# A change to a kernel

A Trainium2 kernel in raw Bass. Each change is traced through the code before it is run; then its result is given, and at the end why.

## The inputs

From the reference program:

~~~python
kernel_name = 'mk_seq_postln_d1_jaxref_r8_6734e9'
~~~

The reference program's inputs, by name, type and shape:

~~~text
L0_attn_x: float32 [8, 256, 128]
L0_attn_Wq: float32 [128, 128]
L0_attn_bq: float32 [128]
L0_attn_Wk: float32 [128, 8]
L0_attn_bk: float32 [8]
L0_attn_Wv: float32 [128, 8]
L0_attn_bv: float32 [8]
L0_attn_Wo: float32 [128, 128]
L0_attn_bo: float32 [128]
L0_ffn_g1: float32 [128]
L0_ffn_g2: float32 [128]
L0_ffn_wq: float32 [128, 1024]
L0_ffn_wk: float32 [128, 256]
L0_ffn_wv: float32 [128, 256]
L0_ffn_wo: float32 [1024, 128]
L0_ffn_router_w: float32 [128, 8]
L0_ffn_router_b: float32 [8]
L0_ffn_w1: float32 [8, 128, 256]
L0_ffn_w2: float32 [8, 128, 256]
L0_ffn_w3: float32 [8, 256, 128]
~~~

## The kernel

This version passes the check below. Parts that the changes do not touch are left out, as marked.

~~~python
from contextlib import ExitStack
import numpy as np
import concourse.bass as bass
from concourse import mybir
F32 = mybir.dt.float32
F32R = mybir.dt.float32r
BF16 = mybir.dt.bfloat16
ALU = mybir.AluOpType
ACT = mybir.ActivationFunctionType
AX = mybir.AxisListType
P = 128
NB, T, C = 8, 256, 128
NT = T // P
NTILES = NB * NT
H = 16
DA = C // H
DB = 64
HKV = 4
G = H // HKV
E, HID = 8, 256
CAP = NB * T // E
EPS_LN, EPS_RMS = 1e-5, 1e-6
NEG = -1e30
NG = 512
QA = DA * (H + 1)
QB = (H + HKV) * DB
DIAG0, OFF, DIAG1 = 0, 1, 2
BLOCKS = {DIAG0: (0, 0), OFF: (0, 1), DIAG1: (1, 1)}
CHUNKS = [(DIAG0, 0), (DIAG0, 1), (OFF, 0), (DIAG1, 0), (OFF, 1), (DIAG1, 1)]
KINDS_A = [DIAG0, OFF, DIAG1]
CHUNKS_A = [(kind, half) for kind in KINDS_A for half in range(2)]
NCH = len(CHUNKS)
PM_A = [("P", "xT")] + [("M", f"m{i}") for i in range(6)] + [("P", "qkv")] \
# ... lines 34 to 43 stand in the diff
FULL = 1
class Ring:
    def __init__(self, order, before=0):
        assert len(order) % 2 == 0
        self.order, self.before = order, before
    def active(self, step):
        return [use for stage, use in self.order if 0 <= step + AHEAD[stage] < NB]
    def stages(self, step):
        return {x for x, a in AHEAD.items() if not isinstance(step, int) or 0 <= step + a < NB}
    def index(self, step, use):
        at = step if isinstance(step, int) else FULL
        ahead = self.before + sum(len(self.active(i)) for i in range(-2, at))
        return ahead + self.active(at).index(use), 0 if isinstance(step, int) else step - FULL
    def bank(self, step, use):
        return self.index(step, use)[0] % 2
    def full(self, step, use):
        fixed, more = self.index(step, use)
        return more * len(self.order) + (fixed + 1)
    def freed(self, step, use):
        fixed, more = self.index(step, use)
        return more * (len(self.order) // 2) + fixed // 2
    def total(self):
        return self.before + NB * len(self.order)
RING_PM_A, RING_ST_A = Ring(PM_A), Ring(ST_A)
RING_PM_B, RING_ST_B = Ring(PM_B, RING_PM_A.total()), Ring(ST_B, RING_ST_A.total())
def consts():
    pos = np.arange(T, dtype=np.float32).reshape(NT, P)
    def freq(d, n):
        return (np.float32(1.0) / np.float32(10000.0) ** (np.arange(0, d, 2, dtype=np.float32) / np.float32(d)))
    fa = freq(DA, DA // 2)
    ang = pos[:, :, None] * fa[None, None, :]
    ca = np.concatenate([np.cos(ang), -np.cos(ang)], -1)
# ... lines 76 to 108 left out
def build(nc, x, Wq, bq, Wk, bk, Wv, bv, Wo, bo, g1, g2, wq, wk, wv, wo, router_w, router_b,
          w1, w2, w3, cf, cb, out):
    with ExitStack() as ctx:
# ... lines 112 to 153 left out
        xT = [sb(f"xT{u}", [P, T]) for u in range(2)]
# ... lines 155 to 242 left out
        pm_full, st_full = sem("pm_full"), sem("st_full")
# ... lines 244 to 246 left out
        probs = sem("probs")
# ... lines 248 to 253 left out
        v_in = sem("v_in")
# ... lines 255 to 276 left out
        def emptied(eng, ring, step, use, back=0):
            free = pm_free if ring in (RING_PM_A, RING_PM_B) else st_free
# ... lines 279 to 296 left out
        def _(sp):
# ... lines 298 to 308 left out
            def row_of_max(ring, s):
                emptied(sp, ring, s, "nmT")
# ... lines 311 to 313 left out
            def step_a(s, u, on):
                for t in range(NT) if "M" in on else ():
# ... lines 316 to 319 left out
            def step_b(s, u, on):
# ... lines 321 to 329 left out
                if "M" in on:
                    row_of_max(RING_PM_B, s)
                if "S" in on:
                    emptied(sp, RING_ST_B, s, "sm1")
# ... lines 334 to 349 left out
        def _(pool):
# ... lines 351 to 379 left out
                        nc.gpsimd.tensor_copy(qz[:, :, :, DA * i:DA * (i + 1)], high[:, :, 0:H, :])
                    places = kz[:, :, :].rearrange("p t (a r) -> p t a r", a=4)
                    one, hi_k = (x[:, :, H:, :].broadcast_to([P, NT, 4, DA]) for x in (both, high))
                    for i in (0, 2):
                        nc.gpsimd.tensor_copy(places[:, :, :, DA * i:DA * (i + 1)], hi_k)
                    nc.gpsimd.tensor_tensor(places[:, :, :, DA:2 * DA], one, hi_k, ALU.subtract).then_inc(kz_in, 1)
            pipeline(pool, step_a)
            def step_b(s, u, on):
                n, m = s + 2, s - 1
                if "P" in on:
                    if some(n - 1):
                        pool.wait_ge(xn_in, n - 1)
                    nc.gpsimd.tensor_copy(xs[u][:, :, :], tiles(x1_all, n)).then_inc(xs_in, 1)
                if "T" in on and not draining(s):
                    pool.wait_ge(b_dma, 32 * s)
                    if "P" in on:
                        pool.wait_ge(xs_in, NB + n + 1)
                    else:
                        pool.wait_ge(v_in, NB)
                        pool.wait_ge(xfa_in, m)
                    for k in range(HKV // 2):
                        ins = nc.gpsimd.tensor_tensor(
                            oT[:, k], pvb[1 - u][:, k, :, :].rearrange("p t (g c) -> p t g c", g=G), oT[:, k], ALU.mult)
                    ins.then_inc(oT_in, 1)
                    pool.wait_ge(oT_in, 1 + s)
                def add_rotary(t):
                    for i in range(3):
                        emptied(pool, RING_PM_B, s, f"qkv{t}{i}")
                        w = 512 if i < 2 else HKV * DB
                        part = qkr[:, t, 512 * i:512 * i + w]
                        nc.gpsimd.tensor_tensor(part, part, prod[:, (3 * t + i) % 2, 0:w], ALU.add) \
                            .then_inc(add_in, 1)
# ... lines 412 to 419 stand in the diff
                    emptied(pool, RING_ST_B, s, "xfT")
                    nc.gpsimd.tensor_copy(xfT_all[:, bass.ds(m * T, T)], xfT[:, :]).then_inc(xfa_in, 1)
                if "P" in on:
                    nc.gpsimd.tensor_copy(vb[u][:, :, :, :].rearrange("p t k d -> p t (k d)"), qkr[:, :, QB:]) \
                        .then_inc(v_in, 1)
            pool.wait_ge(x1_in, NB)
            for u in range(2):
                nc.gpsimd.memset(kdiag[u][:, :, :, :].bitcast(F32), 0.0).then_inc(zeroed, 1)
            pipeline(pool, step_b)
            for e in range(0, E, 2):
                for w in range(2):
                    pool.wait_ge(wh_in, e + (w + 1))
                    nc.gpsimd.tensor_tensor(w12l[:, w, e:e + 2, :], (w1s, w2s)[w][:, e:e + 2, :],
                                            w12h[:, w, e:e + 2, :].bitcast(F32), ALU.subtract).then_inc(wl_in, 1)
        @block.tensor
        def _(pe):
            def pm(ring, s, use):
                b, f = ring.bank(s, use), ring.freed(s, use)
                if some(f):
                    pe.wait_ge(pm_free[b], f)
                return ps_pm[:, b, :]
            def st(ring, s, use):
                b, f = ring.bank(s, use), ring.freed(s, use)
                if some(f):
                    pe.wait_ge(st_free[b], f)
                return ps_o[:, b, :]
            def mask_rows(ring, s, i):
                o = pm(ring, s, f"m{i}")
                heads = 4 if i < 4 else 2
                o = o.rearrange("p (h k) -> p h k", h=heads)
                nc.tensor.matmul(o[:, :, P * (i >= 4):], ident_b, qmask.unsqueeze(1).broadcast_to([P, heads, P]),
                                 start=True, stop=False, skip_group_check=True)
                return o
            def max_rows(ring, s):
                o = pm(ring, s, "nmT")
                emptied(pe, ring, s, "m11")
                nc.tensor.transpose(o[0:NT * H, 0:P], rmax[:, :], ident).then_inc(pm_full, 1)
            def max_rows_a(s, t):
                if "M" in RING_PM_A.stages(s):
# ... lines 459 to 461 left out
                    nc.tensor.transpose(o[0:H, 0:P], rmax[:, H * t:H * (t + 1)], ident).then_inc(pm_full, 1)
            def turn_x(ring, s, src):
                o = pm(ring, s, "xT")
                for t in range(NT):
                    mm = nc.tensor.transpose(o[:, P * t:P * (t + 1)], src[:, t, :], ident)
                mm.then_inc(pm_full, 1)
# ... lines 468 to 470 left out
            def step_a(s, u, on):
                n = s + 2
                def project_out():
                    if "T" in on:
                        for t in range(NT):
# ... lines 476 to 481 left out
                            nc.tensor.matmul(o[:, 0:C], first_row[:, :], boa[:, :],
                                             start=False, stop=True).then_inc(st_full, 1)
                def scores(c):
                    if "S" in on:
                        kind = KINDS_A[c]
                        kt, qt = BLOCKS[kind]
                        need = s * NCH + 2 * c
                        if some(need):
                            pe.wait_ge(probs, need)
                        pe.wait_ge(r_dma[qt], 16 * (s + 1))
                        o = [ps_st[:, a // 2, a % 2, :].rearrange("p (h t) -> p h t", h=4) for a in range(4)]
                        for a in range(4) if kind != OFF else ():
                            nc.tensor.matmul(o[a], ident_b, kmask.unsqueeze(1).broadcast_to([P, 4, P]),
                                             start=True, stop=False)
                        for a in range(4):
                            rows = slice(RG * a, RG * a + NROW + 1)
                            mm = nc.tensor.matmul(o[a], kta[u][rows, a, P * kt:P * (kt + 1)],
                                                  qta[u][rows, :, P * qt:P * (qt + 1)],
                                                  start=kind == OFF, stop=True, tile_position=(RG * a, 0))
                            if a % 2:
                                mm.then_inc(sc_full, 1)
                def values(qt):
                    if "S" in on:
# ... lines 505 to 512 left out
                        mm.then_inc(st_full, 1)
                def turn_values():
                    for t in range(NT) if "T" in on else ():
# ... lines 516 to 521 left out
                        mm.then_inc(st_full, 1)
                def turn_out():
                    for t in range(NT) if "T" in on else ():
# ... lines 525 to 528 left out
                        nc.tensor.transpose(o[:, 0:P], oa_tok[:, t, :, :].rearrange("p h d -> p (h d)"), ident) \
                            .then_inc(st_full, 1)
                def project():
                    if "P" in on:
                        o = pm(RING_PM_A, s, "qkv")
                        emptied(pe, RING_PM_A, s, "xT")
                        k = QA + DA
                        for t in range(NT):
                            nc.tensor.matmul(o[:, k * t:k * (t + 1)], xT[u][:, P * t:P * (t + 1)], wa[:, :],
                                             start=True, stop=False)
                            mm = nc.tensor.matmul(o[:, k * t:k * (t + 1)], first_row[:, :], ba[:, :],
                                                  start=False, stop=True)
                        mm.then_inc(pm_full, 1)
                def turn_qk():
                    if "P" in on:
                        pe.wait_ge(kz_in, n + 1)
                        for t in range(NT):
                            o = pm(RING_PM_A, s, f"qT{t}")
                            for b in range(4):
                                mm = nc.tensor.transpose(o[:, P * b:P * (b + 1)],
                                                         qz[:, t, 4 * b:4 * b + 4, :].rearrange("p h r -> p (h r)"), ident)
                            mm.then_inc(pm_full, 1)
                        for t in range(NT):
                            o = pm(RING_PM_A, s, f"kT{t}")
                            for a in range(4):
                                mm = nc.tensor.transpose(o[:, P * a:P * (a + 1)], kz[:, t, P * a:P * (a + 1)], ident)
                            mm.then_inc(pm_full, 1)
                def maxima(lo, hi):
                    if "M" in on:
                        if lo == 0:
                            emptied(pe, RING_PM_A, s, "kT0", 1)
                            emptied(pe, RING_PM_A, s, "kT1", 1)
                        for i in range(lo, hi):
                            o = mask_rows(RING_PM_A, s, i)
                            q, k = (qta[1 - u][:, i, 0:P], kta[1 - u][:, :, 0:P]) if i < 4 else \
                                (qta[1 - u][:, (i - 4) // 2, P:], kta[1 - u][:, 2 * (i % 2):2 * (i % 2) + 2, :])
                            nc.tensor.matmul(o, q, k, start=False, stop=True, skip_group_check=True) \
                                .then_inc(pm_full, 1)
# ... lines 567 to 569 left out
                scores(0)
                maxima(0, 2)
                turn_values()
                maxima(2, 4)
                if "S" in on:
                    pe.wait_ge(va_in, s + 1)
                values(0)
                scores(1)
                maxima(4, 6)
                project()
                maxima(6, 8)
                max_rows_a(s, 0)
                turn_out()
                scores(2)
                maxima(8, 10)
                project_out()
                maxima(10, 12)
                max_rows_a(s, 1)
                turn_qk()
                values(1)
            pipeline(pe, step_a)
            def step_b(s, u, on):
                n = s + 2
                def scores(c):
                    if "S" in on:
                        kind, half = CHUNKS[c]
                        kt, qt = BLOCKS[kind]
                        pe.wait_ge(probs, (s + NB) * NCH + (c - 1))
                        kk, qq = slice(P * kt, P * (kt + 1)), slice(P * qt, P * (qt + 1))
                        o = [ps_st[:, c % 2, b, :].rearrange("p (h t) -> p h t", h=G) for b in range(2)]
                        for b in range(2):
                            hk = 2 * half + b
                            nc.tensor.matmul(o[b], top_row if kind == OFF else add_row,
                                             nrow[:, G * hk:G * (hk + 1), qq], start=True, stop=False)
                        for kl, ql in ((False, False), (True, False), (False, True)):
                            for b in range(2):
                                rows = slice(DB * b, DB * (b + 1))
                                k = klo[u][rows, half, kk] if kl else kdiag[u][rows, half, b, kk]
                                q = (qlo if ql else qhi)[u][rows, half::2, qq]
                                mm = nc.tensor.matmul(o[b], k, q, start=False, stop=ql, tile_position=(DB * b, 0))
                        mm.then_inc(sc_full, 1)
                def maxima(lo, hi):
                    if "M" in on:
                        for i in range(lo, hi):
                            o = mask_rows(RING_PM_B, s, i)
                            if i < 4:
                                for j in range(2):
                                    mm = nc.tensor.matmul(o[:, 2 * j:2 * j + 2, :], qhi[1 - u][:, 2 * i + j, 0:P],
                                                          kdiag[1 - u][:, j, :, 0:P], start=False, stop=j == 1,
                                                          skip_group_check=True)
                            else:
                                mm = nc.tensor.matmul(o, qhi[1 - u][:, i - 4, P:], kdiag[1 - u][:, i % 2, :, :],
                                                      start=False, stop=True, skip_group_check=True)
                            mm.then_inc(pm_full, 1)
                def values(i):
                    if "S" in on:
                        qt, pair = i // 2, i % 2
                        o = st(RING_ST_B, s, f"pv{i}")
# ... lines 628 to 635 left out
                        mm.then_inc(st_full, 1)
                def weights(qt):
                    if "S" in on:
                        o = st(RING_ST_B, s, f"sm{qt}")
# ... lines 640 to 645 left out
                        mm.then_inc(st_full, 1)
                def project(t):
                    if "P" in on:
                        if t == 0:
                            emptied(pe, RING_PM_B, s, "xT")
                        for i in range(3):
                            o = pm(RING_PM_B, s, f"qkv{t}{i}")
                            nc.tensor.matmul(o, xT[u][:, P * t:P * (t + 1)], wqkv[:, 512 * i:512 * (i + 1)],
                                             start=True, stop=True).then_inc(pm_full, 1)
                def turn_qk(t):
                    for i in range(3) if "P" in on else ():
                        o = pm(RING_PM_B, s, f"qkT{t}{i}")
                        pe.wait_ge(add_in, 6 * n + (3 * t + i + 1))
                        for j in range(4 if i < 2 else 2):
                            mm = nc.tensor.transpose(o[:, P * j:P * (j + 1)],
                                                     qkr[:, t, 512 * i + P * j:512 * i + P * (j + 1)], ident)
                        mm.then_inc(pm_full, 1)
                def project_out():
                    for t in range(NT) if "T" in on else ():
                        o = st(RING_ST_B, s, f"wo{t}")
                        if t == 0:
                            pe.wait_ge(oT_in, 1 + s)
                        for j in range(H // 2):
                            mm = nc.tensor.matmul(o[:, 0:C], oT[:, j % 2, t, j // 2, :], wob[:, j, :],
                                                  start=j == 0, stop=j == H // 2 - 1)
                        mm.then_inc(st_full, 1)
                if "S" in on:
                    pe.wait_ge(n_dma, 32 * (s + 1))
                scores(0)
                maxima(0, 2)
                scores(1)
                maxima(2, 4)
                if "S" in on:
                    pe.wait_ge(v_in, s + 1)
                values(0)
                if "P" in on:
                    pe.wait_ge(xn_in, n + 1)
                    turn_x(RING_PM_B, s, xn)
                scores(2)
# ... lines 685 to 702 stand in the diff
                    o = st(RING_ST_B, s, "xfT")
                    pe.wait_ge(xf_in, s)
# ... lines 705 to 711 stand in the diff
                    for t in range(NT):
                        nc.tensor.matmul(o[:, E * t:E * (t + 1)], xfT[:, P * t:P * (t + 1)], rw[:, :],
                                         start=True, stop=False)
# ... lines 715 to 721 stand in the diff
                pe.wait_ge(oh_in, 1)
                o = ps_o[:, 0, 0:2 * NTILES * E].rearrange("p (k t e) -> p k t e", k=2, t=NTILES)
                nc.tensor.matmul(o, tri, oh_b[:, :, :, :], start=True, stop=False, skip_group_check=True)
                for i in range(NTILES - 1):
                    mm = nc.tensor.matmul(o[:, :, i + 1:, :], cbt[:, CB_ONES:CB_ONES + P],
                                          oh_b[:, :, i, :].unsqueeze(2).broadcast_to([P, 2, NTILES - 1 - i, E]),
                                          start=False, stop=i == NTILES - 2, skip_group_check=True)
                mm.then_inc(cnt_in, 1)
            def group(j):
                pe.wait_ge(xgl_in, j + 1)
                def up(e):
                    for k in range(HK):
                        i = HK * e + k
                        need = j * (E * HK) + (i - 1)
                        if some(need):
                            pe.wait_ge(prod_e, need)
                        for w in range(2):
                            pe.wait_ge(wl_in, 2 * (e // 2) + (w + 1))
                            wh, wl = w12h[:, w, e, P * k:P * (k + 1)], w12l[:, w, e, P * k:P * (k + 1)]
                            nc.tensor.matmul(ps_st[:, i % 2, w, :], wh, xgh, start=True, stop=False)
                            nc.tensor.matmul(ps_st[:, i % 2, w, :], wh, xgl, start=False, stop=False)
                            mm = nc.tensor.matmul(ps_st[:, i % 2, w, :], wl, xgh, start=False, stop=True)
                        mm.then_inc(up_full, 1)
                def down(e):
                    pe.wait_ge(hid_in, j * (E * HK) + HK * (e + 1))
                    need = j * E + (e - 1)
                    if some(need):
                        pe.wait_ge(acc_in, need)
                    for t in range(GT):
                        for k in range(HK):
                            mm = nc.tensor.matmul(ps_pm[:, e % 2, C * t:C * (t + 1)], hid[:, e % 2, k, P * t:P * (t + 1)],
# ... lines 753 to 764 left out
        def _(dve):
# ... lines 766 to 782 left out
            def reduce_rows(ring, s, lo, hi, heads_of):
                for i in range(lo, hi):
                    b = ring.bank(s, f"m{i}")
                    dve.wait_ge(pm_full, ring.full(s, f"m{i}"))
                    nc.vector.tensor_reduce(heads_of(i), ps_pm[:, b, :].rearrange("p (h k) -> p h k", h=4 if i < 4 else 2),
                                            AX.X, ALU.max).then_inc(pm_free[b], 1)
            def step_a(s, u, on):
# ... lines 790 to 793 left out
                def maxima(lo, hi):
                    if "M" in on:
                        reduce_rows(RING_PM_A, s, lo, hi, heads)
                def rotate():
                    if "P" not in on:
                        return
                    b = RING_PM_A.bank(s, "qkv")
                    dve.wait_ge(pm_full, RING_PM_A.full(s, "qkv"))
                    if some(n):
                        dve.wait_ge(kz_in, n)
                    def heads(ap, lo, hi):
                        return ap[:, :, 0:QA].rearrange("p t (h d) -> p t h d", d=DA)[:, :, :, lo:hi]
                    def tab(k, lo, hi):
                        return rot_a[:, k, :, lo:hi].unsqueeze(2).broadcast_to([P, NT, HA, hi - lo])
                    src = ps_pm[:, b, 0:NT * (QA + DA)].rearrange("p (t k) -> p t k", t=NT)
                    m1, m2 = (prod[:, i, 0:NT * QA].rearrange("p (t k) -> p t k", t=NT) for i in range(2))
                    half = DA // 2
                    nc.vector.tensor_tensor(heads(m1, 0, DA), heads(src, 0, DA), tab(0, 0, DA), ALU.mult)
                    nc.vector.tensor_tensor(heads(m2, 0, half), heads(src, half, DA), tab(1, 0, half), ALU.mult)
                    nc.vector.tensor_tensor(heads(m2, half, DA), heads(src, 0, half), tab(1, half, DA), ALU.mult) \
                        .then_inc(prod_in, 1)
                    nc.vector.tensor_copy(qkr[:, :, QA:QA + DA], src[:, :, QA:]).then_inc(pm_free[b], 1)
                    dve.wait_ge(prod_in, n + 1)
                    nc.vector.tensor_tensor(qkr[:, :, 0:QA], m1, m2, ALU.add).then_inc(rot_in, 1)
                    dve.wait_ge(rot_in, n + 1)
                    nc.vector.tensor_copy(hr[:, :, :], qkr[:, :, 0:QA]).then_inc(chain_k, 1)
                def split():
                    if "P" not in on:
                        return
                    if "S" in on:
                        dve.wait_ge(st_full, RING_ST_A.full(s, "pv1"))
                    nc.vector.tensor_copy(va[u][:, :, 0:DA], qkr[:, :, QA:QA + DA]).then_inc(va_in, 1)
                def normalise():
                    for t in range(NT) if "T" in on else ():
                        b = RING_ST_A.bank(s, f"tv{t}")
                        dve.wait_ge(st_full, RING_ST_A.full(s, f"tv{t}"))
# ... lines 830 to 835 left out
                def residual():
# ... lines 837 to 840 left out
                    for t in range(NT):
                        b = RING_ST_A.bank(s, f"wo{t}")
                        dve.wait_ge(st_full, RING_ST_A.full(s, f"wo{t}"))
# ... lines 844 to 863 left out
                maxima(0, 2)
                normalise()
                maxima(2, 6)
                rotate()
                maxima(6, 10)
                residual()
                maxima(10, 12)
                layernorm()
                split()
            pipeline(dve, step_a)
            def step_b(s, u, on):
# ... lines 875 to 878 left out
                def maxima(lo, hi):
                    if "M" in on:
                        reduce_rows(RING_PM_B, s, lo, hi, heads)
                def rotate(t):
                    for i in range(3) if "P" in on else ():
                        b = RING_PM_B.bank(s, f"qkv{t}{i}")
                        dve.wait_ge(pm_full, RING_PM_B.full(s, f"qkv{t}{i}"))
                        at = 6 * n + (3 * t + i)
                        if some(at - 1):
                            dve.wait_ge(add_in, at - 1)
                        w, nh = (512, 8) if i < 2 else (HKV * DB, HKV)
                        half = DB // 2
                        def heads(ap, lo, hi):
                            return ap.rearrange("p (h d) -> p h d", h=nh)[:, :, lo:hi]
                        def tab(k, lo, hi):
                            return rot_b[:, k, t, lo:hi].unsqueeze(1).broadcast_to([P, nh, hi - lo])
                        src, m2 = ps_pm[:, b, 0:w], prod[:, (3 * t + i) % 2, 0:w]
                        if i == 2:
                            nc.vector.tensor_copy(qkr[:, t, QB:], ps_pm[:, b, w:])
                        nc.vector.tensor_tensor(heads(qkr[:, t, 512 * i:512 * i + w], 0, DB), heads(src, 0, DB),
                                                tab(0, 0, DB), ALU.mult)
                        nc.vector.tensor_tensor(heads(m2, 0, half), heads(src, half, DB), tab(1, 0, half), ALU.mult)
                        nc.vector.tensor_tensor(heads(m2, half, DB), heads(src, 0, half), tab(1, half, DB),
                                                ALU.mult).then_inc(pm_free[b], 1)
                def split(t):
                    for i in range(3) if "P" in on else ():
                        b = RING_PM_B.bank(s, f"qkT{t}{i}")
                        dve.wait_ge(hi_in, 6 * n + (3 * t + i + 1))
                        cols = slice(P * t, P * (t + 1))
                        src = ps_pm[:, b, :].rearrange("p (j t) -> p j t", j=4)
                        if i < 2:
                            ins = nc.vector.tensor_tensor(qlo[u][:, 4 * i:4 * i + 4, cols], src,
                                                          qhi[u][:, 4 * i:4 * i + 4, cols].bitcast(F32), ALU.subtract)
                        else:
                            for k in range(2):
                                half = slice(DB * k, DB * (k + 1))
                                ins = nc.vector.tensor_tensor(klo[u][half, :, cols], src[half, 0:2],
                                                              kdiag[u][half, :, k, cols].bitcast(F32), ALU.subtract)
                        ins.then_inc(pm_free[b], 1)
                if "P" in on:
                    dve.wait_ge(xs_in, NB + n + 1)
                    mean_square(xs[u], root_p, chain_p, CHAIN_B * n, var_p)
                maxima(0, 2)
                if "T" in on:
                    dve.wait_ge(s_dma, 32 * s)
                    nc.vector.reciprocal(sums[:, :], sums[:, :]).then_inc(inv_sb, 1)
                maxima(2, 4)
                if "P" in on:
                    dve.wait_ge(r0_p, n + 1)
                    newton(root_p, chain_p, CHAIN_B * n + 2)
                    for t in range(NT):
                        ins = nc.vector.scalar_tensor_tensor(xn[:, t, :], xs[u][:, t, :], root_p.r[:, t:t + 1],
                                                             g1b[:, :], ALU.mult, ALU.mult)
                    ins.then_inc(xn_in, 1)
                if "T" in on and draining(s):
                    dve.wait_ge(b_dma, 32 * s)
                    for k in range(HKV // 2):
# ... lines 936 to 944 stand in the diff
                        dve.wait_ge(st_full, RING_ST_B.full(s, f"wo{t}"))
                        nc.vector.tensor_tensor(y[:, t, :], ps_o[:, b, 0:C], tiles(x1_all, m)[:, t, :],
                                                ALU.add).then_inc(st_free[b], 1)
                    for t in range(NT):
# ... lines 949 to 955 stand in the diff
                    newton(root_t, chain_t, CHAIN_A * NB + CHAIN_B * m + 2)
                    if some(m):
                        dve.wait_ge(xfa_in, m)
                    for t in range(NT):
# ... lines 960 to 972 stand in the diff
                dve.wait_ge(xgh_in, j + 1)
                nc.vector.tensor_tensor(xgl, xfT_all[:, bass.ds(j * NG, NG)], xgh.bitcast(F32), ALU.subtract) \
                    .then_inc(xgl_in, 1)
            def route():
                at = [0]
                def link(ins):
                    at[0] += 1
                    ins.then_inc(chain_r, 1)
                    dve.wait_ge(chain_r, at[0])
                def per_expert(ap):
                    return ap.unsqueeze(2).broadcast_to([P, NTILES, E])
                def per_tile(ap):
                    return ap.unsqueeze(1).broadcast_to([P, NTILES, E])
                TT, V = nc.vector.tensor_tensor, nc.vector
                last = RING_ST_B.total()
                dve.wait_ge(st_free[last % 2], last // 2)
                dve.wait_ge(st_free[1 - last % 2], (last + 1) // 2)
                src = lg_all
                for k in range(2):
                    link(V.tensor_reduce(top[:, k, :], src[:, :, :], AX.X, ALU.max))
                    link(TT(rt[:, 0], src[:, :, :], per_expert(top[:, k, :]), ALU.is_equal))
                    link(TT(rt[:, 0], rt[:, 0], per_tile(down), ALU.mult))
                    link(V.tensor_reduce(ru[:, 0], rt[:, 0], AX.X, ALU.max))
                    link(TT(oh[:, k], rt[:, 0], per_expert(ru[:, 0]), ALU.is_equal))
                    if k == 0:
                        link(V.scalar_tensor_tensor(rt[:, 1], oh[:, 0], -3e38, lg_all[:, :, :], ALU.mult, ALU.add))
                        src = rt[:, 1]
                link(V.tensor_copy(oh_b[:, :, :, :], oh[:, :, :, :]))
                V.tensor_tensor(ru[:, 1], top[:, 1, :], top[:, 0, :], ALU.subtract).then_inc(oh_in, 1)
                dve.wait_ge(xfa_in, NB)
                low_tokens(0)
# ... lines 1004 to 1096 left out
        def _(act):
# ... lines 1098 to 1112 left out
            def neg_max(ring, s, count):
                b = ring.bank(s, "nmT")
                act.wait_ge(pm_full, ring.full(s, "nmT"))
# ... lines 1116 to 1119 left out
            def turned_x(ring, s, u):
                b = ring.bank(s, "xT")
                act.wait_ge(pm_full, ring.full(s, "xT"))
                nc.scalar.activation(xT[u][:, :], ps_pm[:, b, 0:T], ACT.Copy).then_inc(pm_free[b], 1)
# ... lines 1124 to 1128 left out
            def step_a(s, u, on):
                n, m = s + 2, s - 1
                def turned(name, to):
                    if "P" in on:
                        for t in range(NT):
                            b = RING_PM_A.bank(s, f"{name}{t}")
                            act.wait_ge(pm_full, RING_PM_A.full(s, f"{name}{t}"))
# ... lines 1136 to 1138 left out
                def neg_max_a(t):
                    if "M" in on:
                        b = RING_PM_A.bank(s, f"nm{t}")
                        act.wait_ge(pm_full, RING_PM_A.full(s, f"nm{t}"))
# ... lines 1143 to 1146 left out
                def take_values(qt):
                    if "S" in on:
                        b = RING_ST_A.bank(s, f"pv{qt}")
                        act.wait_ge(st_full, RING_ST_A.full(s, f"pv{qt}"))
                        nc.scalar.activation(pvs[:, qt, :], ps_o[:, b, :], ACT.Copy).then_inc(st_free[b], 1)
                def take_turned():
                    for t in range(NT) if "T" in on else ():
                        b = RING_ST_A.bank(s, f"ot{t}")
                        act.wait_ge(st_full, RING_ST_A.full(s, f"ot{t}"))
                        nc.scalar.activation(oTa[:, P * t:P * (t + 1)], ps_o[:, b, 0:P], ACT.Copy) \
                            .then_inc(st_free[b], 1)
                def exp(c):
                    if "S" in on:
                        exp_chunk(s, c, CHUNKS_A[c], DA ** -0.5)
                if "P" in on:
                    turned_x(RING_PM_A, s, u)
                exp(0)
                exp(1)
                take_values(0)
                exp(2)
                exp(3)
                neg_max_a(0)
                take_turned()
                exp(4)
                exp(5)
# ... lines 1172 to 1178 left out
            def step_b(s, u, on):
                n, m = s + 2, s - 1
                def exp(c):
                    if "S" in on:
                        exp_chunk(s + NB, c, CHUNKS[c], DB ** -0.5)
                def take_values(i):
                    if "S" in on:
                        b = RING_ST_B.bank(s, f"pv{i}")
                        act.wait_ge(st_full, RING_ST_B.full(s, f"pv{i}"))
                        if i == 0 and some(s - 1):
                            act.wait_ge(oT_in, 1 + s - 1)
                        nc.scalar.activation(pvb[u][:, i % 2, i // 2, :], ps_o[:, b, :], ACT.Copy) \
                            .then_inc(st_free[b], 1)
                def take_weights(qt):
                    if "S" in on:
                        b = RING_ST_B.bank(s, f"sm{qt}")
                        act.wait_ge(st_full, RING_ST_B.full(s, f"sm{qt}"))
                        if qt == 0 and some(s):
                            act.wait_ge(s_dma, 32 * s)
                        nc.scalar.activation(smb[:, qt, :], ps_o[:, b, :], ACT.Copy).then_inc(st_free[b], 1)
                def high_parts(t):
                    for i in range(3) if "P" in on else ():
                        b = RING_PM_B.bank(s, f"qkT{t}{i}")
                        act.wait_ge(pm_full, RING_PM_B.full(s, f"qkT{t}{i}"))
                        src = ps_pm[:, b, :].rearrange("p (j t) -> p j t", j=4)
                        cols = slice(P * t, P * (t + 1))
                        if i < 2:
                            ins = nc.scalar.activation(qhi[u][:, 4 * i:4 * i + 4, cols], src, ACT.Copy)
                        else:
                            for k in range(2):
                                half = slice(DB * k, DB * (k + 1))
                                ins = nc.scalar.activation(kdiag[u][half, :, k, cols], src[half, 0:2], ACT.Copy)
                        ins.then_inc(hi_in, 1)
                exp(0)
                if "P" in on:
                    inverse_root(root_p, var_p, ln_p, r0_p, n + 1)
                exp(1)
                take_values(0)
                if "P" in on:
                    turned_x(RING_PM_B, s, u)
                exp(2)
                take_values(1)
                take_weights(0)
# ... lines 1222 to 1232 stand in the diff
                    b = RING_ST_B.bank(s, "xfT")
                    act.wait_ge(st_full, RING_ST_B.full(s, "xfT"))
# ... lines 1235 to 1242 stand in the diff
                nc.scalar.activation(xgh, xfT_all[:, bass.ds(j * NG, NG)], ACT.Copy).then_inc(xgh_in, 1)
            def group(j):
                def copy(i):
                    act.wait_ge(up_full, j * (E * HK) + (i + 1))
                    need = j * (E * HK) + (i - 1)
                    if some(need):
                        act.wait_ge(prod_e, need)
                    nc.scalar.activation(asb[:, i % 2, :], ps_st[:, i % 2, 0, :], ACT.Copy).then_inc(a_in, 1)
                def gelu(i):
                    act.wait_ge(prod_e, j * (E * HK) + (i + 1))
                    need = j * E + (i // HK - 1)
                    if i % HK == 0 and some(need):
                        act.wait_ge(down_full, need)
                    nc.scalar.activation(hid[:, i // HK % 2, i % HK, :], gated[:, i % 2, :], ACT.Gelu).then_inc(hid_in, 1)
                copy(0)
                for i in range(E * HK):
                    if i + 1 < E * HK:
                        copy(i + 1)
                    if i + 2 == E * HK and another(j):
                        high_tokens(j + 1)
                    gelu(i)
            act.wait_ge(w12_in, 32)
            for e in range(0, E, 2):
                for w in range(2):
                    nc.scalar.activation(w12h[:, w, e:e + 2, :], (w1s, w2s)[w][:, e:e + 2, :], ACT.Copy) \
                        .then_inc(wh_in, 1)
            act.wait_ge(xfa_in, NB)
            high_tokens(0)
            act.wait_ge(oh_in, 1)
            nc.scalar.activation(ru[:, 2], ru[:, 1], ACT.Exp).then_inc(e_in, 1)
            nc.scalar.preload_act_table_set("gelu_and_others")
# ... lines 1274 to 1291 left out
~~~

## The check

Each version is built for the chip and then run in the instruction-level simulator with its race detector on. The run must end, and the outputs must be finite and agree with the reference within bounds. A version can fail by a data race, a semaphore race, a deadlock, NaN or inf, wrong values, a read of memory that it has not written, or a refusal by the build. The simulator fills memory that was never written with NaN and refuses most reads of bytes that still belong to an earlier tile. The race detector takes semaphore waits and drains, with what follows from them, as order. Queue order serves between TensorE's matmuls and transposes, except in the row-tile case below; on another engine it does not order a compute instruction's write after an earlier compute instruction's read, whatever the distance. It also counts as data races, when nothing orders them, two engines on one PSUM bank and 32-partition quadrant, reads included; two matmuls from different row tiles of one tiling mode into one bank and quadrant; and two Pool instructions in which different Q7 cores both read or both write the same 16 partitions, the cores being counted from each operand's start partition. A wait on an engine's compute instruction covers its earlier compute instructions. Most reads of SBUF or PSUM bytes last written under another tensor's name are refused, padding included.

## Change 1, to the kernel above

~~~diff
--- before.py
+++ after.py
@@ -34,10 +34,10 @@
     + [("M", "m6"), ("M", "m7"), ("M", "nm0")] + [("M", f"m{i}") for i in range(8, 12)] + [("M", "nm1")] \
     + [("P", "qT0"), ("P", "qT1"), ("P", "kT0"), ("P", "kT1")]
 ST_A = [("T", "tv0"), ("T", "tv1"), ("S", "pv0"), ("T", "ot0"), ("T", "ot1"), ("T", "wo0"), ("T", "wo1"), ("S", "pv1")]
-PM_B = [("M", f"m{i}") for i in range(4)] + [("P", "xT"), ("M", "m4"), ("M", "m5"), ("M", "m6"), ("M", "m7")] \
-    + [("P", f"qkv0{i}") for i in range(3)] + [("M", "m8"), ("M", "m9")] \
-    + [("P", f"qkv1{i}") for i in range(3)] + [("M", "m10"), ("M", "m11"), ("M", "nmT")] \
-    + [("P", f"qkT{t}{i}") for t in range(NT) for i in range(3)]
+PM_B = [("M", f"m{i}") for i in range(4)] + [("P", "xT"), ("M", "m4"), ("M", "m5")] \
+    + [("P", f"qkv0{i}") for i in range(3)] + [("M", "m6"), ("M", "m7")] + [("P", f"qkv1{i}") for i in range(3)] \
+    + [("M", "m8"), ("M", "m9")] + [("P", f"qkT0{i}") for i in range(3)] + [("M", "m10"), ("M", "m11"), ("M", "nmT")] \
+    + [("P", f"qkT1{i}") for i in range(3)]
 ST_B = [("S", "pv0"), ("S", "pv1"), ("S", "sm0"), ("S", "pv2"), ("T", "wo0"), ("T", "wo1"), ("S", "pv3"), ("S", "sm1"),
         ("T", "xfT"), ("T", "lg")]
 AHEAD = {"P": 2, "M": 1, "S": 0, "T": -1}
@@ -412,8 +412,8 @@
                 if "P" in on:
                     add_rotary(0)
                     add_rotary(1)
-                if "P" in on:
-                    pool.wait_ge(pm_full, RING_PM_B.full(s, "qkT00"))
+                if "P" in on and "S" in on:
+                    pool.wait_ge(st_full, RING_ST_B.full(s, "pv3"))
                 if "T" in on:
                     pool.wait_ge(xf_in, m + 1)
                     nc.gpsimd.tensor_copy(tiles(xf_all, m), xf[:, :, :])
@@ -685,18 +685,20 @@
                 maxima(4, 6)
                 values(1)
                 weights(0)
+                project(0)
                 scores(3)
                 maxima(6, 8)
-                project(0)
                 values(2)
+                project(1)
+                scores(4)
                 maxima(8, 10)
-                scores(4)
+                turn_qk(0)
                 project_out()
-                project(1)
                 maxima(10, 12)
                 scores(5)
                 if "M" in on:
                     max_rows(RING_PM_B, s)
+                turn_qk(1)
                 values(3)
                 weights(1)
                 if "T" in on:
@@ -705,7 +707,6 @@
                     for t in range(NT):
                         mm = nc.tensor.transpose(o[:, P * t:P * (t + 1)], xf[:, t, :], ident)
                     mm.then_inc(st_full, 1)
-                turn_qk(0)
                 if "T" in on:
                     o = st(RING_ST_B, s, "lg")
                     emptied(pe, RING_ST_B, s, "xfT")
@@ -715,7 +716,6 @@
                         mm = nc.tensor.matmul(o[:, E * t:E * (t + 1)], ones_f[0:1], rb[:, :],
                                               start=False, stop=True)
                     mm.then_inc(st_full, 1)
-                turn_qk(1)
             pe.wait_ge(wb_in, WB_IN)
             pipeline(pe, step_b)
             def counts():
@@ -936,9 +936,12 @@
                         ins = nc.vector.tensor_tensor(
                             oT[:, k], pvb[1 - u][:, k, :, :].rearrange("p t (g c) -> p t g c", g=G), oT[:, k], ALU.mult)
                     ins.then_inc(oT_in, 1)
-                maxima(4, 8)
+                maxima(4, 6)
                 rotate(0)
+                maxima(6, 8)
+                rotate(1)
                 maxima(8, 10)
+                split(0)
                 if "T" in on:
                     for t in range(NT):
                         b = RING_ST_B.bank(s, f"wo{t}")
@@ -949,7 +952,6 @@
                         emptied(dve, RING_ST_B, s, f"wo{t}")
                     nc.vector.tensor_tensor(tiles(z_all, m), tiles(x1_all, m), y[:, :, :], ALU.add).then_inc(z_in, 1)
                     mean_square(y, root_t, chain_t, CHAIN_A * NB + CHAIN_B * m, var_t)
-                rotate(1)
                 maxima(10, 12)
                 if "T" in on:
                     dve.wait_ge(r0_t, NB + m + 1)
@@ -960,13 +962,12 @@
                         ins = nc.vector.scalar_tensor_tensor(xf[:, t, :], y[:, t, :], root_t.r[:, t:t + 1],
                                                              g2b[:, :], ALU.mult, ALU.mult)
                     ins.then_inc(xf_in, 1)
-                split(0)
+                split(1)
                 if "T" in on:
                     b = RING_ST_B.bank(s, "lg")
                     dve.wait_ge(st_full, RING_ST_B.full(s, "lg"))
                     nc.vector.tensor_copy(tiles(lg_all, m), ps_o[:, b, 0:NT * E].rearrange("p (t e) -> p t e", t=NT)) \
                         .then_inc(st_free[b], 1)
-                split(1)
             dve.wait_ge(wb_in, WB_IN)
             pipeline(dve, step_b)
             def low_tokens(j):
@@ -1222,11 +1223,13 @@
                 exp(3)
                 take_values(2)
                 exp(4)
+                high_parts(0)
+                exp(5)
                 if "T" in on:
                     inverse_root(root_t, var_t, ln_t, r0_t, NB + m + 1)
-                exp(5)
                 if "M" in on:
                     neg_max(RING_PM_B, s, s + 1)
+                high_parts(1)
                 take_values(3)
                 take_weights(1)
                 if "T" in on:
@@ -1235,8 +1238,6 @@
                     if some(m):
                         act.wait_ge(xfa_in, m)
                     nc.scalar.activation(xfT[:, :], ps_o[:, b, 0:T], ACT.Copy).then_inc(st_free[b], 1)
-                high_parts(0)
-                high_parts(1)
             act.wait_ge(zeroed, 6)
             pipeline(act, step_b)
             def high_tokens(j):
~~~

### Trace

1. Hunks in diff order.
- `PM_B`: reorders the `ps_pm` ring for phase B; banks, `pm_full` and `pm_free` counts follow from it.
- Pool: the wait before the `vb[u]` copy changes from `qkT00` on `pm_full` to `pv3` on `st_full`, only when P and S are both on.
- PE: `project(0)`, `project(1)`, `scores(4)`, `turn_qk(0)` and `turn_qk(1)` move earlier, in three hunks.
- DVE: `maxima(4, 8)` is split in two, and `rotate(1)`, `split(0)` and `split(1)` move, in three hunks.
- ACT: `high_parts(0)` goes after `exp(4)`, `inverse_root` goes after `exp(5)`, and `high_parts(1)` goes after `neg_max`, in two hunks.

2. Ring arithmetic. The new `PM_B` in a full step has m0-m3 at 0-3, xT 4, m4-m5 5-6, qkv00-02 7-9, m6-m7 10-11, qkv10-12 12-14, m8-m9 15-16, qkT00-02 17-19, m10-m11 20-21, nmT 22, qkT10-12 23-25. That is 26 entries, even as `Ring` asserts, with 13 P and 13 M, so step -2 has 13 uses and steps -1 and 0 have 26 each. The symbolic step starts at 65 plus `before`, and a full step keeps parity. No total changes.

3. Does PE issue in ring order? PE now runs maxima(0,2), maxima(2,4), `turn_x`, maxima(4,6), project(0), maxima(6,8), project(1), maxima(8,10), turn_qk(0), maxima(10,12), max_rows, turn_qk(1). This equals `PM_B`. In step -2 it reduces to xT, six qkv, six qkT, also in order. In step 6 only M remains: m0 to m11, nmT. `ST_B` on PE is still pv0, pv1, sm0, pv2, wo0, wo1, pv3, sm1, xfT, lg. Counts and use names agree.

4. Do consumers free banks correctly? DVE takes m0-m5, qkv0, m6-m7, qkv1, m8-m9, qkT0, m10-m11, qkT1. ACT frees xT and nmT. `pm` makes PE wait for the previous use of the same bank before writing, so the increments on one `pm_free[b]` are serial although two engines give them. `qkT` is read by ACT, then by DVE after `dve.wait_ge(hi_in, 6 * n + (3 * t + i + 1))`; the two never share a bank at once. A semaphore race or a bank conflict does not arise here.

5. Can P of step s overwrite operands that S of step s still needs? Here n = s+2, so `qhi[u]`, `kdiag[u]`, `qlo[u]` and `klo[u]` are exactly the buffers of `scores` in step s. In the old order both `turn_qk` followed `scores(5)`; now `turn_qk(0)` precedes it, so `high_parts(0)` may run beside `scores(5)`.
- `high_parts(0)` and `split(0)` write `cols = slice(0, 128)`.
- `scores(5)` is `CHUNKS[5] = (DIAG1, 1)` with `BLOCKS[DIAG1] = (1, 1)`; `kk` and `qq` are both 128:256. It touches no column of tile 0.
- `scores(4)` is `(OFF, 1)`, `(0, 1)`, and reads key columns 0:128. It was moved to before `turn_qk(0)`. Scores 0-3 are earlier still.

ACT waits on `pm_full` for `qkT00`, which PE gives after `scores(4)`; the task text counts a wait on an engine's compute instruction as covering its earlier compute instructions. `turn_qk(1)` is after `scores(5)`, so writes of 128:256 follow the last reader. DVE's `qlo`/`klo` writes inherit this through `hi_in`. The disjoint columns close it.

6. Do the next step's readers see finished operands? m0 of step s+1 waits for the bank used two places before: `qkT11` of step s, freed by `split(1)` at i=1. That orders all of tile 0 and m0 reads only `0:P`. m1 waits for `qkT12`, which completes tile 1 before m4 needs it. The last two ring entries are as before. `scores` of a step read operands made two steps earlier; at step 7, the operands of step 5 were already ordered by m0 and m1 of step 6. Closed.

7. `vb[u]` on Pool. The last reader of the old contents is `values(3)` of step s. `turn_qk(0)` now precedes it, so the old wait would not cover it; the new `pool.wait_ge(st_full, RING_ST_B.full(s, "pv3"))` waits for its last matmul. With S off and P on (steps -2 and -1) the two buffers get their first phase-B writes, with no phase-B values reader yet. The source `qkr[:, :, QB:]` is written by `rotate` at i=2 before the freeing increment, and `add_rotary` does `emptied` on `qkv{t}2`, so both copies are finished. The next DVE write there waits `add_in` for at least 6(n+1)+1, an add that Pool issues after the `vb` copy. Closed.

8. `prod` and `qkr`. `rotate(1)` now closely follows `rotate(0)`; the wait `add_in, at - 1` keeps two-slot reuse right: at t=1, i=0, at = 6n+3 and it needs 6n+2 adds, so the add that read slot 1 at (0,1) is done. `turn_qk(t)` waits for 6n+3t+i+1 adds. The next step's `rotate(0)` waits on `qkv00`, which PE issues after `turn_qk(1)`, so `qkr` is not overwritten under a transpose.

9. Deadlock, full step. PE m6 (10) needs qkv01 (8), freed in `rotate(0)`. qkv12 (14) needs qkv10, freed in `rotate(1)`, needing adds from Pool; Pool's earlier wait `b_dma, 32 * s` depends on the previous step's sums and the reciprocal that DVE does before maxima(2,4). qkT00 needs m8. qkT02 (19) needs qkT00 freed: ACT reaches `high_parts(0)` after `exp(4)`, whose scores precede `turn_qk(0)`, and DVE reaches `split(0)` after m9. m10 needs qkT01 freed, again `split(0)`. DVE then needs wo0 and wo1, which PE issues before m10.

10. Deadlock, second half. `max_rows` needs m11 reduced; DVE gets there after its mean square. qkT11 (24) needs nmT (22), freed by ACT after `exp(5)` and `inverse_root`; its variance comes from that mean square, and `scores(5)` is already issued. qkT12 (25) needs `split(1)` at i=0; DVE comes through `r0_t`, given by ACT before `neg_max`, and `hi_in` comes from `high_parts(1)` on qkT10. values(3) at ST index 6 needs wo0 freed; xfT needs pv3 freed, after `high_parts(1)`; lg needs xfT taken. Pool's `pv3` wait needs nothing from Pool except adds already issued. No cycle appears among the printed waits.

11. Edges. Step -2: xT, rotate both tiles, then high and split of each; same engine orders as PE. Step 0: T off, S on; `pv3` exists. Steps 6 to 8: P off, so the moved blocks vanish and the `pv3` wait is skipped. The bodies of `mean_square`, `newton` and `exp_chunk` are left out. `mean_square(y, ...)` previously sat between the two rotations and now follows both; the printed lines show no buffer shared with them.

12. `nrow` and `rmax`. `max_rows` still follows `scores(5)`, and SP waits for nmT emptied, so the row is replaced after its last reader. `rmax` is rewritten only after next step's m0, which PE issues after nmT. Operand shapes and engines are unchanged everywhere.

13. Weighing. No fault was found. The riskiest new access is `high_parts(0)` writing `qhi[u]` and `kdiag[u]` while `scores(5)` may still run; `BLOCKS = {DIAG0: (0, 0), OFF: (0, 1), DIAG1: (1, 1)}` with chunk 5 being `(DIAG1, 1)` keeps the columns disjoint. The second, `vb[u]`, is closed by the `pv3` wait. The forecast is a pass, with the unseen helper bodies as the remaining doubt.

Verdict before the run: it passes the check (chance of passing: 88 in 100).

### Result

The version passed the check. It also gave the right result on a Trainium2 chip.

## Why change 1 passed

A near version failed with a data race:

~~~text
RaceCondition: Single-core race (core 0)
READ(vb0) without proper synchronization with prior op WRITE(vb0) which is Pool instruction #100, but this READ is only synchronized with Pool instructions through #99.
Prior Instruction I-398 :  PL TensorCopy wait:S[pm_full]>=217 out=[dt.float32@vb0_set:[[512, 128], [1, 512]]] in=[dt.float32@qkr_set+1280:[[3072, 128], [1536, 2], [1, 256]]]  update:S[v_in]++1
Current Instruction I-1903 :  PE Matmult wait:S[probs]>=54 out=[dt.float32@ps_o_set:[[1024, 64], [1, 512]]] in=[dt.float32@pt_set+3072:[[6144, 128], [1, 512]], dt.float32@vb0_set+128:[[512, 128], [1, 64]]] start_tensor_calc=True stop_tensor_calc=False tile_size=(128, 64) tile_position=(0, 0) 
~~~

From that version to this one:

~~~diff
--- before.py
+++ after.py
@@ -413,6 +413,6 @@
                     add_rotary(0)
                     add_rotary(1)
-                if "P" in on:
-                    pool.wait_ge(pm_full, RING_PM_B.full(s, "qkT00"))
+                if "P" in on and "S" in on:
+                    pool.wait_ge(st_full, RING_ST_B.full(s, "pv3"))
                 if "T" in on:
                     pool.wait_ge(xf_in, m + 1)
~~~

The easiest place to break was the reuse of `vb[u]`. In step s Pool copies sequence n = s+2 into it, while `values(3)` of step s still reads the old contents. `turn_qk(0)` now comes before `scores(5)` and `values(3)` on PE, so completion of `qkT00` no longer implies that this reader is done. Before the change `turn_qk(0)` stood after `values(3)`, and the old wait covered it.

The line that holds is `pool.wait_ge(st_full, RING_ST_B.full(s, "pv3"))`: it is met only when the last matmul of `values(3)` has finished. Steps -2 and -1 have S off, and no phase-B values reader precedes them.

The near version kept the `qkT00` wait. Its message names Pool's copy with `S[pm_full]>=217`: 160 phase-A entries, 13 + 26 for steps -2 and -1, then index 17 and one more, so `qkT00` of step 0. The reader, a PE matmul into `ps_o`, waits `S[probs]>=54` = 8·6 + 6, the end of step 0's chunks, which fits `values(3)` of step 0. Nothing orders the pair.

The rule is from the code and the check: a wait protects the bytes that a compute instruction reads only if the signalled instruction is the last reader of those bytes itself, or a later compute instruction of that reader's engine, or is ordered after the reader by further waits or drains.

The trace in hindsight. The forecast was right. Step 7 decided it: it found that the old wait would no longer cover `values(3)` and closed it with the `pv3` wait, as the near run shows.

Step 10 is false in "needs nothing from Pool except adds already issued": PE's `project_out`, ahead of `values(3)`, waits `oT_in`, which Pool gives when not draining, and `turn_x` waits `xn_in`, which depends on Pool's `xs_in`. Both come earlier in Pool's step, so no cycle follows.

Step 11 is too broad in "the moved blocks vanish": with P off the moved `project`, `turn_qk`, `rotate`, `high_parts` and `split` calls do nothing, but `scores(4)`, which depends on S, stays on in steps 6 and 7, and the moved `inverse_root`, which depends on T, stays on through step 8. Their new places do no harm there.

Step 9 on `b_dma` rests on left-out SP lines, step 11 on unseen helper bodies, and step 12 partly on left-out code. The pass settles the deadlock and overlap doubts for this version.

To carry over. When a matmul or transpose group moves earlier on its queue, recheck each wait elsewhere that used its completion as proof that an old buffer had been read, and find which instruction is now the last reader.
